# A change to a kernel

A Trainium2 kernel in raw Bass. Each change is traced through the code before it is run; then its result is given, and at the end why.

## The kernel

This version passes the check below. Parts that the changes do not touch are left out, as marked.

~~~python
from contextlib import ExitStack
import concourse.bass as bass
from concourse import mybir
F32 = mybir.dt.float32
U8 = mybir.dt.uint8
I32 = mybir.dt.int32
U32 = mybir.dt.uint32
ALU = mybir.AluOpType
ACT = mybir.ActivationFunctionType
AX_X = mybir.AxisListType.X
P = 128
D = 128
KT = 4
BLOCK = P * KT
LN_EPS = 1e-5
NEG_SLOPE = 0.2
BIG = 1e30
TINY = 1e-30
SKIP = 1 << 20
# ... lines 20 to 26 stand in the diff
PEEL = 10
RING = 8
EW = 320
class Chain:
    def __init__(self, eng, sem, i, per):
        self.eng, self.sem, self.base, self.per, self.k = eng, sem, i * per, per, 0
# ... lines 33 to 38 left out
    def run(self, ins):
        self.need(self.mark(ins))
# ... lines 41 to 46 left out
        self.n, self.i, self.m, self.s2, self.s4, self.t4 = n, i, m, m % 2, m % 4, i + m // 4
class Pass:
# ... lines 49 to 56 left out
    def sb(self, name, shape, dt=F32):
        return self.ctx.enter_context(self.nc.sbuf_tensor(f"{self.name}_{name}", shape, dt))
    def ps(self, name, banks=1):
        return self.ctx.enter_context(self.nc.psum_tensor(f"{self.name}_{name}", [P, 512] if banks == 1 else [P, banks, 512], F32))
    def sem(self, name):
        self.owned.append(self.nc.alloc_semaphore(f"{self.name}_{name}"))
        return self.owned[-1]
    def sems(self, name, n):
        return [self.sem(f"{name}{k}") for k in range(n)]
    def block(self):
        return self.ctx.enter_context(self.nc.Block())
def spread(ap, n):
    return ap.unsqueeze(1).to_broadcast([ap.shape[0], n, ap.shape[1]])
def fan(ap, n):
    return ap.unsqueeze(2).to_broadcast([ap.shape[0], ap.shape[1], n])
# ... lines 72 to 74 left out
def done(eng, sem, b, back=0):
    if not isinstance(b.n, int) or b.n >= back:
        eng.wait_ge(sem, b.n + (1 - back))
def landed(eng, sems, b, back=0, each=16):
    if not isinstance(b.n, int) or b.n >= back:
        eng.wait_ge(sems[b.s4], (b.t4 + (1 if back == 0 else 0)) * each)
# ... lines 81 to 85 left out
def times(eng, steps, n, loop=True):
    steps = [(s[0], s[1], s[2] if len(s) > 2 else n) for s in steps]
    lo, hi = max(lag for _, lag, _ in steps), min(lag + k for _, lag, k in steps)
    lo = max(lo + 4, PEEL)
    rounds = max((hi - lo) // 4, 0) if loop else 0
    def at_time(t, i=None, m=0):
        for step, lag, k in steps:
            if i is not None:
                step(Block(t - lag, i, m - lag))
            elif 0 <= t - lag < k:
                step(Block(t - lag, 0, t - lag))
    for t in range(lo):
        at_time(t)
    if rounds:
        with eng.Fori(0, rounds) as i:
            for u in range(4):
                at_time(i * 4 + (lo + u), i, lo + u)
    for t in range(lo + rounds * 4, max(lag + k for _, lag, k in steps)):
        at_time(t)
class Kernel:
# ... lines 106 to 109 left out
        self.NBLK = -(-N // BLOCK)
        self.NP = self.NBLK * BLOCK
        self.K = K = C
        self.KG = self.G
# ... lines 114 to 118 left out
    def dense_at(self, ap, n, f0=0, f1=None):
        v = ap[0:self.NP, f0:f1 if f1 else ap.shape[1]]
        return v.rearrange("(b p k) d -> b p k d", p=P, k=KT)[bass.ds(n, 1)].rearrange("b p k d -> (b p) k d")
    def slot_at(self, ap, base, n, f1=None):
        v = ap[base:base + self.ND, 0:f1 if f1 else ap.shape[1]]
        return v.rearrange("(b p k) d -> b p k d", p=P, k=KT)[bass.ds(n, 1)].rearrange("b p k d -> (b p) k d")
    def build(self):
        nc, C, K, NP, ND, HALF, KG = self.nc, self.C, self.K, self.NP, self.ND, self.HALF, self.KG
        self.rec_s = self.dram("records", (1 + ND + 1, REC))
        self.rec_d = self.rec_s[1:1 + ND]
        self.same_d = self.dram("same_as_before", (ND,), U8)
# ... lines 130 to 136 stand in the diff
        self.n0 = self.dram("n0_rows", (NP + ND, D))
        self.oh_d = self.dram("kinds", (8, ND))
# ... lines 139 to 141 left out
        self.st = [self.dram(f"sage_rows{l}", (NP + ND, D)) for l in range(3)]
# ... lines 143 to 145 left out
        with ExitStack() as ctx:
            def keep(name, shape, dt=F32):
                return ctx.enter_context(nc.sbuf_tensor(name, shape, dt))
# ... lines 149 to 161 left out
            with ExitStack() as gat:
                self.rend = gat.enter_context(nc.sbuf_tensor("rend", [P, K], F32))
                self.asad = gat.enter_context(nc.sbuf_tensor("asad", [P, K, 2], F32))
                self.prev01 = gat.enter_context(nc.sbuf_tensor("prev01", [HALF, 2, P], F32))
                self.head01 = gat.enter_context(nc.sbuf_tensor("head01", [HALF, 2, P], F32))
                self.next01 = gat.enter_context(nc.sbuf_tensor("next01", [HALF, 2, P], F32))
                self.carry01 = gat.enter_context(nc.sbuf_tensor("carry01", [HALF, 2, P], F32))
                self.pen_row = gat.enter_context(nc.sbuf_tensor("pen_row", [1, 2, K], F32))
# ... lines 170 to 175 stand in the diff
                    self.mapv = early.enter_context(nc.sbuf_tensor("mapv", [P, KG, KT, 4], F32))
                    self.records()
# ... lines 178 to 182 left out
                self.H = gat.enter_context(nc.sbuf_tensor("H", [P, K, T0W], F32))
# ... lines 184 to 211 left out
    def run(self, name, *makers):
        with Pass(self.nc, name) as q:
            self.run_in(q, *[m(q) for m in makers])
# ... lines 215 to 238 left out
    def records(self):
        a, C, G, K, NP, rec_s, ident = self.a, self.C, self.G, self.K, self.NP, self.rec_s, self.ident
        ND = self.ND
        NJ = NP // P
        with Pass(self.nc, "rec") as q:
# ... lines 244 to 259 left out
            tr, tk, dm, dk = (q.sem(n) for n in ("edges_turned", "edges_kept", "dots_made", "dots_kept"))
            snz, snr, mpz, mpr, recz, recr, st_ = (q.sem(n) for n in ("ends_zeroed", "ends_ready", "map_zeroed", "map_ready", "rec_zeroed", "rec_ready", "stored"))
# ... lines 262 to 264 left out
            def _(sp):
# ... lines 266 to 271 left out
                def load(b):
                    done(sp, tr, b, 4)
                    sp.dma_start(ea[:, b.s4, :, :], e_v[bass.ds(b.n, 1)].rearrange("g p k d -> (g p) k d")).then_inc(eld[b.s4], 16)
                times(sp, [(load, 0)], G)
                sp.wait_ge(recr, 1)
                sp.dma_start(self.rec_d.rearrange("(c p) w -> p c w", p=P), rec[:, :, :]).then_inc(st_, 16)
                sp.wait_ge(st_, 16 * 4)
# ... lines 279 to 285 stand in the diff
                act.wait_ge(wt, 1)
                act.activation(weT[:, :, :].rearrange("p l d -> p (l d)"), psw[:, :], ACT.Copy).then_inc(wtk, 1)
                def keep_edges(b):
                    done(act, tr, b)
                    done(act, dm, b, 2)
                    act.activation(eaT[:, b.s2, :], psE[b.s2][:, :], ACT.Copy).then_inc(tk, 1)
                times(act, [(keep_edges, 0)], G)
            @block.gpsimd
            def _(pool):
                pool.memset(ident[:, :], 0.0).then_inc(idr, 1)
# ... lines 296 to 299 left out
                pool.iota(self_map[:, :, 0], [[1, NJ]], base=0, channel_multiplier=NJ, allow_small_or_imprecise_dtypes=True).then_inc(mpr, 1)
# ... lines 301 to 355 left out
    def order(self):
        a, C, G, ident, rec_d = self.a, self.C, self.G, self.ident, self.rec_d
# ... lines 358 to 371 left out
            row = q.sb("row", [P, BLOCK])
            before = q.sb("before", [P, BLOCK])
# ... lines 374 to 466 left out
    def graph(self):
        K, KG, HALF, ND, ident, rec_s = self.K, self.KG, self.HALF, self.ND, self.ident, self.rec_s
        RW = P + 2
        with Pass(self.nc, "graph") as q:
            rl = q.sb("rl", [HALF, 2, RW, REC])
            d = q.sb("d", [HALF, 2, RW])
            before = q.sb("before", [HALF, 2, P], U8)
# ... lines 474 to 548 left out
            def _(v):
# ... lines 550 to 564 left out
                v.sem_inc(fr, 1)
# ... lines 566 to 576 left out
                    last = v.tensor_tensor_scan(flat(F[:, f]), flat(self.prev01[:, :, :]), flat(val[:, f]), 0.0, ALU.mult, ALU.add)
                st.run(last)
                st.run(v.drain())
# ... lines 580 to 586 stand in the diff
                v.sem_inc(fk, 1)
                v.wait_ge(et, 1)
                v.memset(crow[:, :, 0:1], 0.0)
# ... lines 590 to 599 left out
                v.sem_inc(cr, 1)
# ... lines 601 to 613 left out
                v.sem_inc(fr, 1)
# ... lines 615 to 620 left out
                v.sem_inc(tmr, 1)
                v.tensor_copy(self.shareD[:, :], pf[2][:, 0:K])
    def weights(self):
        a, ident, Wg, cg = self.a, self.ident, self.Wg, self.cg
        with Pass(self.nc, "prep") as q:
            W = q.sb("W", [P, 4, D])
            WT = q.sb("WT", [P, 4, D])
            Wt = q.sb("Wt", [P, 4, TW])
            att = q.sb("att", [P, 4, 2])
# ... lines 630 to 635 stand in the diff
            block = q.block()
            @block.sync
            def _(sp):
                sp.dma_start(W[:, :, :], a["L0_gnn_W"].rearrange("l i o -> i l o")).then_inc(ld, 16)
                sp.dma_start(att[:, :, :], a["L0_att_cols"].rearrange("l o t -> o l t")).then_inc(ld, 16)
                sp.dma_start(ln[:, :, :], a["L0_ln_cols"].rearrange("l o t -> o l t")).then_inc(ld, 16)
                for l in range(4):
                    sp.dma_start(brow[:, l, :], a["L0_gnn_bias"][l].partition_broadcast(P)).then_inc(ld, 16)
                sp.dma_start(self.b3[:, :], a["L0_gnn_ln_beta"][3].partition_broadcast(P)).then_inc(ld, 16)
                sp.dma_start(self.g3[:, :], a["L0_gnn_ln_gamma"][3].partition_broadcast(P)).then_inc(ld, 16)
# ... lines 646 to 661 left out
            def _(act):
                act.wait_ge(tr, 1)
                act.activation(WT[:, :, :].rearrange("p l d -> p (l d)"), pt[:, :], ACT.Copy).then_inc(tk, 1)
            @block.vector
            def _(v):
# ... lines 667 to 671 left out
                st.run(v.tensor_reduce(mean[:, 1, :], brow[:, :, :], AX_X, ALU.add))
                st.run(v.drain())
                st.run(v.tensor_scalar(mean[:, :, :], mean[:, :, :], -1.0 / D, None, ALU.mult))
# ... lines 675 to 680 stand in the diff
                st.run(v.tensor_copy(Wt[:, :, AS:AD + 1], pa[:, 0:8].rearrange("p (l t) -> p l t", t=2)))
                st.run(v.drain())
                v.sem_inc(fr, 1)
                v.tensor_copy(Wg[:, 0, :], Wt[:, 0, :])
                for l in range(1, 4):
                    v.tensor_scalar(Wg[:, l, :], Wt[:, l, :], ln[:, l - 1, 0:1], None, ALU.mult)
                v.wait_ge(cm, 1)
# ... lines 688 to 722 stand in the diff
                bound = pool.to_reg(NP * 2 * T0W // 4 - 1)
                pool.wait_ge(ir, 1)
                for c in range(K):
                    if c >= RING:
                        pool.wait_ge(placed[c % RING], c // RING * 16)
                    pool.indirect_dma_start(pieces, bass.IndirectOffsetOnAxis(mput[:, c:c + 1], 0), self.mapv[:, c // KT, c % KT, :], None,
                                            bounds_check=bound, oob_is_err=False).then_inc(placed[c % RING], 16)
                for j in range(RING):
                    pool.wait_ge(placed[j], len(range(j, K, RING)) * 16)
            @block.tensor
            def _(pe):
                def turn(b):
# ... lines 735 to 741 stand in the diff
                    done(pe, om, b, 2)
                    for k in range(KT):
                        mm = pe.matmul(pM[b.s2][:, k // 2, (k % 2) * TW:(k % 2 + 1) * TW], xT[:, b.s2, k * P:(k + 1) * P], self.Wg[:, 0, :], start=True, stop=True)
# ... lines 745 to 747 left out
            def _(act):
                def keep(b):
                    done(act, tr, b)
                    done(act, mm_, b, 2)
                    act.activation(xT[:, b.s2, :], pT[b.s2][:, :], ACT.Copy).then_inc(tk, 1)
# ... lines 753 to 772 stand in the diff
        xin = q.sems("x_in", 4)
        gr, va, bs, ag, s2, rr2, gate, nb, nm = (q.sem(n) for n in ("gamma_done", "x_added", "stats_made", "aggregated", "deviation2_ready",
                                                                 "scale2_ready", "gate", "shift_ready", "normed"))
        return e, xin, gr, va, bs, ag, s2, rr2, gate, nb, nm
    def end_steps(self, parts, y_of, rr, y_ready, r_ready, x_at, stored, gamma_row):
        e, xin, gr, va, bs, ag, s2, rr2, gate, nb, nm = parts
        def load_x(sp):
            def step(b):
                done(sp, va, b, 4)
                sp.dma_start(e["xx"][:, b.s4], x_at(b.n)).then_inc(xin[b.s4], 16)
            return step
        def gamma(v):
# ... lines 785 to 795 left out
        def add_x(v):
            def step(b):
                done(v, gr, b)
                landed(v, xin, b)
                v.tensor_tensor(e["v"][:, b.s4], e["v"][:, b.s4], e["xx"][:, b.s4], ALU.add).then_inc(va, 1)
            return step
        def stats(v):
# ... lines 803 to 808 left out
        def aggregate(v):
# ... lines 810 to 817 left out
        def deviation2(act):
            def step(b):
                done(act, ag, b)
                done(act, rr2, b, 2)
                act.activation(e["sd2"][:, b.s2, :], e["mv"][:, b.s4, :, 1], ACT.Sqrt, bias=self.eps_c[:, 0:1]).then_inc(s2, 1)
            return step
        def scale2(v):
            def step(b):
                done(v, s2, b)
                done(v, nm, b, 4)
                v.reciprocal(e["r2"][:, b.s4, :], e["sd2"][:, b.s2, :]).then_inc(rr2, 1)
            return step
        def shift(v):
# ... lines 831 to 834 left out
        def norm(act):
            o = e.get("o", e["v"])
            def step(b):
                done(act, nb, b)
                if o is not e["v"] and stored:
                    landed(act, stored, b, 4)
                for k in range(KT):
                    last = act.activation(o[:, b.s4, k, :], e["v"][:, b.s4, k, :], ACT.Identity, scale=e["r2"][:, b.s4, k:k + 1], bias=e["nb"][:, b.s4, k:k + 1])
                last.then_inc(nm, 1)
            return step
        return {f.__name__: f for f in (load_x, gamma, add_x, stats, aggregate, deviation2, scale2, shift, norm)}
    def soft(self, l):
        K, HALF, ident, H = self.K, self.HALF, self.ident, self.H
# ... lines 848 to 962 left out
    def slots(self, l):
        K, KG, NP, ND, ident, H = self.K, self.KG, self.NP, self.ND, self.ident, self.H
# ... lines 965 to 971 stand in the diff
            pT = [q.ps(f"T{j}") for j in range(2)]
            pS = q.ps("S")
            hin, stored = q.sems("rows_in", 4), q.sems("stored", 4)
            ow, um, tr, scn, sq, ssm, vr, sdm, rrd = (q.sem(n) for n in ("own_weighed", "weighed", "turned", "summed", "squares_made", "squares_summed",
# ... lines 976 to 985 stand in the diff
                wm, rsc, om, ac = (q.sem(n) for n in ("product_made", "scaled", "result_ready", "heads_kept"))
            block = q.block()
            here, base = (self.d0, 0) if l == 0 else (self.tab[l], NP)
            @block.sync
            def _(sp):
                def load(b):
                    done(sp, um, b, 4)
                    sp.dma_start(hs[:, b.s4], self.slot_at(here, base, b.n, D)).then_inc(hin[b.s4], 16)
# ... lines 994 to 1004 stand in the diff
            def _(pe):
                def turn(b):
# ... lines 1007 to 1013 stand in the diff
                    done(pe, vr, b, 1)
                    for k in range(KT):
                        mm = pe.matmul(pS[:, k:k + 1], sqT[:, b.s2, k * P:(k + 1) * P], self.ones[:, :], start=True, stop=True)
                    mm.then_inc(ssm, 1)
                def product(b):
                    done(pe, scn, b)
                    done(pe, rsc, b, 2)
                    for k in range(KT):
                        mm = pe.matmul(pM[b.s2][:, k // 2, (k % 2) * TW:(k % 2 + 1) * TW], yT[:, b.s4, k * P:(k + 1) * P], self.Wg[:, l + 1, :], start=True, stop=True)
# ... lines 1023 to 1031 stand in the diff
            def _(act):
                def own(b):
                    landed(act, hin, b)
# ... lines 1035 to 1037 left out
                def square(b):
                    done(act, scn, b)
                    done(act, ssm, b, 2)
                    act.activation(sqT[:, b.s2, :], yT[:, b.s4, :], ACT.Square, scale=D ** -0.5).then_inc(sq, 1)
                def deviation(b):
                    done(act, vr, b)
                    done(act, rrd, b, 4)
                    act.activation(sd[:, b.s4, :], ve[:, b.s4, :], ACT.Sqrt).then_inc(sdm, 1)
                def scaled(b):
# ... lines 1047 to 1050 left out
                    for k in range(KT):
                        last = act.activation(res[:, b.s4, k, :], pM[b.s2][:, k // 2, (k % 2) * TW:(k % 2 + 1) * TW], ACT.Copy, scale=rr[:, b.s4, k:k + 1])
                    last.then_inc(rsc, 1)
# ... lines 1054 to 1068 stand in the diff
                    done(v, tr, b)
                    done(v, scn, b, 1)
                    done(v, yr if end else wm, b, 4)
                    done(v, sq, b, 4)
                    first = isinstance(b.n, int) and b.n == 0
                    v.tensor_tensor_scan(yT[:, b.s4, :], self.same[:, bass.ds(b.n * BLOCK, BLOCK)], pT[b.s2][:, :],
                                         0.0 if first else yT[:, (b.m - 1) % 4, BLOCK - 1:BLOCK], ALU.mult, ALU.add).then_inc(scn, 1)
                def variance(b):
                    done(v, ssm, b)
                    done(v, sdm, b, 4)
# ... lines 1079 to 1092 stand in the diff
        keep = self.keep
        self.cvec = keep("cvec", [P, D])
        self.Ws, self.Wn = keep("Ws", [P, 3, D]), keep("Wn", [P, 3, D])
        self.sb = keep("sage_b", [P, 3])
        self.Wl = keep("Wl", [P, 2 * D])
        self.nak = keep("nak", [P, self.NBLK * KT])
    def plain_constants(self):
        a, ND, nc, ident = self.a, self.ND, self.nc, self.ident
        with Pass(nc, "plain") as q:
# ... lines 1102 to 1108 left out
            ld, ch, vr, sr, tr, st_ = (q.sem(n) for n in ("loaded", "steps", "variance_ready", "deviation_ready", "rows_ready", "stored"))
# ... lines 1110 to 1134 left out
            def _(v):
                st = Chain(v, ch, 0, 100)
                v.wait_ge(ld, 16 * N_LD)
                def centre(x, to):
                    st.run(v.tensor_reduce(to, x, AX_X, ALU.add))
                    st.run(v.tensor_scalar(to, to, -1.0 / D, None, ALU.mult))
                    return fan(to, D)
# ... lines 1142 to 1173 left out
    def constants(self):
        a, K, NP, ND, nc, keep = self.a, self.K, self.NP, self.ND, self.nc, self.keep
# ... lines 1176 to 1224 left out
                def centre(x, to):
                    st.run(v.tensor_reduce(to, x, AX_X, ALU.add))
                    st.run(v.tensor_scalar(to, to, -1.0 / D, None, ALU.mult))
                    return fan(to, D)
# ... lines 1229 to 1238 left out
        a, KG, ident = self.a, self.KG, self.ident
# ... lines 1240 to 1250 left out
            gate, tr, tk, hm, hk, wm, um = (q.sem(n) for n in ("gate", "turned", "turned_kept", "hidden_made", "hidden_kept", "weights_made", "result_ready"))
# ... lines 1252 to 1343 left out
        self.kn, self.l, self.last = kn, l, l == 2
# ... lines 1345 to 1350 left out
        self.junk = q.sb("junk", [P, KT, D])
        self.ss, self.sd, self.rr = (q.sb(n, [P, 4, KT]) for n in ("ss", "sd", "rr"))
        self.pt = [q.ps(f"t{j}") for j in range(2)]
        self.pw = [q.ps(f"w{j}") for j in range(2)]
        self.gin, self.ohin, self.pin = (q.sems(n, 4) for n in ("rows_in", "kinds_in", "before_in"))
        if l < 2:
            self.stored, self.ystored = q.sems("stored", 4), q.sems("y_stored", 4)
        (self.mtm, self.mtk, self.scn, self.wm, self.scd, self.pb, self.ym, self.sq, self.sdm, self.rrd) = (
            q.sem(n) for n in ("messages_made", "messages_kept", "summed", "product_made", "means_ready", "bias_added", "mixed",
                               "squares_made", "deviation_ready", "scale_ready"))
# ... lines 1361 to 1367 left out
            self.res = q.sb("res", [P, 4, KT, D])
# ... lines 1369 to 1371 left out
                q.sem(n) for n in ("store_gate", "x_beta", "out_turned", "out_kept", "rows_made", "rows_kept"))
        else:
            self.u = q.sb("u", [P, 4, KT, D])
            self.un, self.um = q.sem("normed"), q.sem("result_ready")
    def sync(self, sp):
        kn, l = self.kn, self.l
# ... lines 1378 to 1383 left out
        def load_x(b):
            done(sp, self.parts[3], b, 4)
            sp.dma_start(self.parts[0]["xx"][:, b.s4], kn.slot_at(kn.n0, kn.NP, b.n)).then_inc(self.parts[1][b.s4], 16)
# ... lines 1387 to 1405 left out
        kn, l = self.kn, self.l
# ... lines 1407 to 1416 left out
        kn, l = self.kn, self.l
# ... lines 1418 to 1446 left out
        kn, l = self.kn, self.l
# ... lines 1448 to 1473 left out
        def norm(b):
            done(act, self.ntr, b, 4)
            self.e["norm"](act)(b)
# ... lines 1477 to 1490 left out
        kn, l = self.kn, self.l
# ... lines 1492 to 1508 left out
        def norm(b):
            done(v, self.rrd, b)
            landed(v, self.stored, b, 4)
            for k in range(KT):
                last = v.scalar_tensor_tensor(self.u[:, b.s4, k, :], self.y[:, b.s4, k, :], self.rr[:, b.s4, k:k + 1], kn.lw[:, l, :], ALU.mult, ALU.mult)
            last.then_inc(self.un, 1)
# ... lines 1515 to 1521 left out
        def add_x(b):
            done(v, self.xb, b)
            self.e["add_x"](v)(b)
# ... lines 1525 to 1531 left out
        self.kn, self.l, self.last = kn, l, l == 2
# ... lines 1533 to 1538 left out
        self.res = q.sb("res", [P, 4, KT, D])
        self.pt = [q.ps(f"t{j}") for j in range(2)]
        self.po = q.ps("o")
        self.gin, self.hin, self.stored, self.tstored = (q.sems(n, 4) for n in ("rows_in", "own_in", "stored", "turned_stored"))
        self.shin = None if l else q.sems("shares_in", 4)
        (self.tr, self.scn, self.shr, self.ownm, self.zm, self.tk, self.rm, self.rk) = (
            q.sem(n) for n in ("turned", "summed", "means_ready", "own_made", "mixed", "result_kept", "rows_made", "rows_kept"))
# ... lines 1546 to 1559 left out
        kn, l = self.kn, self.l
# ... lines 1561 to 1585 left out
        kn = self.kn
# ... lines 1587 to 1595 left out
        kn, l = self.kn, self.l
# ... lines 1597 to 1635 left out
        kn, l = self.kn, self.l
# ... lines 1637 to 1675 left out
        kn, l = self.kn, self.l
# ... lines 1677 to 1718 left out
        self.kn = kn
# ... lines 1720 to 1727 left out
        self.junk = q.sb("junk", [P, KT, D])
        self.ss, self.sd, self.rr = (q.sb(n, [P, 4, KT]) for n in ("ss", "sd", "rr"))
        self.pt = q.ps("t", 2)
        self.pw = [q.ps(f"w{j}", 2) for j in range(2)]
        self.gin, self.stored = q.sems("rows_in", 4), q.sems("placed", 4)
        self.uin, self.bin_ = q.sems("weights_in", 2), q.sems("base_in", 2)
        (self.a1, self.mm, self.tr, self.scn, self.wm, self.alm, self.vm, self.sq, self.sdm, self.rrd, self.om) = (
            q.sem(n) for n in ("dots_ready", "messages_ready", "turned", "summed", "product_made", "alpha_ready",
                               "mixed", "squares_made", "deviation_ready", "scale_ready", "result_ready"))
    def sync(self, sp):
        kn = self.kn
# ... lines 1739 to 1746 left out
        kn = self.kn
# ... lines 1748 to 1770 left out
        kn = self.kn
# ... lines 1772 to 1788 left out
        kn = self.kn
# ... lines 1790 to 1802 left out
        kn = self.kn
# ... lines 1804 to 1842 left out
        def norm(b):
            done(v, self.rrd, b)
            v.tensor_tensor(self.v[:, b.s4], self.v[:, b.s4], fan(self.rr[:, b.s4, :], D), ALU.mult).then_inc(self.om, 1)
        return [(alpha, 5), (scale, 7), (run_sums, 3), (mix, 5), (norm, 7), (dots, 1), (messages, 1)]
class Logits:
    def __init__(self, kn, q, l, banks=None):
        self.kn, self.l = kn, l
        HALF, K = kn.HALF, kn.K
# ... lines 1851 to 1860 left out
    def tensor(self, pe):
        kn, HALF, ident, pA, pB = self.kn, self.kn.HALF, self.kn.ident, self.pA, self.pB
# ... lines 1863 to 1880 left out
        kn, K, HALF, pA, pB = self.kn, self.kn.K, self.kn.HALF, self.pA, self.pB
        flat = lambda ap: ap.rearrange("r g p -> r (g p)")
        lt, ends, crow, ccol, adm, erow = self.lt, self.ends, self.crow, self.ccol, self.adm, self.erow
        st = Chain(v, self.ch, 0, 20)
# ... lines 1885 to 1905 left out
def gather_rows(kn, pool, got, table, index, rows, width, before=()):
    K, bound = kn.K, pool.to_reg(rows - 1)
    for c in range(K):
# ... lines 1909 to 1911 left out
        if c >= RING:
            pool.wait_ge(got[c % RING], c // RING * 16)
        pool.indirect_dma_start(kn.H[:, c, 0:width], None, table, bass.IndirectOffsetOnAxis(index[:, c:c + 1], 0),
                                bounds_check=bound, oob_is_err=False).then_inc(got[c % RING], 16)
    for j in range(RING):
        pool.wait_ge(got[j], len(range(j, K, RING)) * 16)
class FirstRows(Stream):
    def __init__(self, kn, q):
        self.kn = kn
        self.dg = kn.H[:, kn.K - 8 * KT:kn.K, :].rearrange("p c w -> p (c w)").rearrange("p (r k w) -> p r k w", r=4, k=KT)
        self.attr = kn.lt[:, :, :].rearrange("p o k -> p (o k)").rearrange("p (k o) -> p k o", o=2)
        self.dgot, self.dput, self.got = q.sems("slot_rows_in", 4), q.sems("slot_rows_stored", 4), q.sems("edge_rows_in", RING)
        self.logits = Logits(kn, q, 0)
    def sync(self, sp):
        kn, dg = self.kn, self.dg
# ... lines 1927 to 1935 stand in the diff
        kn = self.kn
        last_row = pool.to_reg(kn.NP - 1)
        for g in range(kn.KG):
            if g >= 4:
                pool.wait_ge(self.dput[g % 4], g // 4 * 64)
# ... lines 1941 to 1959 left out
        self.kn, self.l = kn, l
# ... lines 1961 to 1966 left out
        kn = self.kn
# ... lines 1968 to 1976 left out
class PlainLayers(Stream):
# ... lines 1978 to 1980 left out
        self.kn = kn
        self.hx = q.sb("hx", [P, 4, KT, D])
        self.res = {l: q.sb(f"res{l}", [P, 4, KT, TW]) for l in (1, 2, 3)}
        self.sqr = {l: q.sb(f"sq{l}", [P, KT, D]) for l in (1, 2, 3)}
        self.hT = {l: q.sb(f"hT{l}", [P, 2, BLOCK]) for l in (1, 2, 3)}
        self.ss, self.sd, self.rr = ({l: q.sb(f"{n}{l}", [P, 4, KT]) for l in (1, 2, 3)} for n in ("ss", "sd", "rr"))
        self.pT = [q.ps(f"T{j}") for j in range(2)]
        self.pM = [q.ps(f"M{j}", 2) for j in range(2)]
        self.hin = q.sems("rows_in", 4)
        self.stored = {l: q.sems(f"stored{l}_", 4) for l in (1, 2, 3)}
        self.tr, self.tk, self.pm, self.om, self.sq, self.sm, self.sdm, self.rrd = (
            {l: q.sem(f"{n}{l}") for l in (1, 2, 3)} for n in ("turned", "turned_kept", "product_made", "result_ready", "squares_made", "sums_ready",
                                                               "deviation_ready", "scale_ready"))
# ... lines 1994 to 2003 left out
    def bank_free(self, pe, sems, b, j):
        turn, e = b.n + self.WORK[j][1], j - 2
        while True:
            l, behind = self.WORK[e % 3]
            n = turn + e // 3 - behind
            if not isinstance(n, int) or 0 <= n < self.kn.NBLK:
                pe.wait_ge(sems[l], n + 1)
# ... lines 2011 to 2021 left out
    def ends(self):
        return [(bare, 0, self.kn.NBLK), (bare, 10, self.kn.NBLK)]
    def sync(self, sp):
        kn = self.kn
# ... lines 2026 to 2032 stand in the diff
        return [(load, 0, kn.NBLK)] + self.each(store, 2) + self.ends()
    def stores_landed(self, sp):
        for l in (1, 2, 3):
            all_landed(sp, self.stored[l], self.kn.NBLK)
    def tensor(self, pe):
        kn = self.kn
        def turn(b, l, j):
# ... lines 2040 to 2043 left out
            mm.then_inc(self.tr[l], 1)
# ... lines 2045 to 2054 left out
        kn = self.kn
# ... lines 2056 to 2076 left out
    def vector(self, v):
        kn = self.kn
# ... lines 2079 to 2083 left out
        def scale(b, l, j):
# ... lines 2085 to 2102 left out
        self.kn, self.lo, self.n = kn, lo, n
        t = lambda name, ring: q.sb(f"pl_{name}", [P, ring, KT, D])
        self.hx, self.xx, self.n0, self.u = t("h", 4), t("x", 4), t("n0", 4), t("u", 2)
# ... lines 2106 to 2108 left out
        self.st = [t(f"s{j}", 2) for j in range(3)]
        self.base, self.f = t("base", 4), t("f", 2)
        self.bn, self.mv = q.sb("pl_bn", [P, 2, KT, 6]), q.sb("pl_mv", [P, 4, KT, 2])
        (self.ss3, self.sd3, self.rr3, self.sd2, self.rr2, self.nb, self.ssu, self.sdu, self.rru, self.sdz, self.rrz, self.nar, self.epz, self.ssb, self.sdo, self.rro) = (
            q.sb(f"pl_{name}", [P, 4, KT]) for name in ("ss3", "sd3", "rr3", "sd2", "rr2", "nb", "ssu", "sdu", "rru", "sdz", "rrz", "nar", "epz", "ssb", "sdo", "rro"))
        self.pt, self.ph, self.pr, self.pz, self.pzr, self.p1, self.p2, self.pS = (q.ps(f"pl_p_{name}") for name in ("t", "h", "r", "z", "zr", "1", "2", "S"))
        self.hin, self.xin, self.nst, self.ost = (q.sems(f"pl_{name}", 4) for name in ("rows_in", "x_in", "n0_stored", "out_stored"))
# ... lines 2116 to 2140 left out
        def load_x(b):
            done(sp, self.on_normed, b, 4)
            sp.dma_start(self.xx[:, b.s4], self.rows(kn.t0w, b, XB, XB + D)).then_inc(self.xin[b.s4], 16)
# ... lines 2144 to 2223 left out
        def deviation2(b):
            done(act, self.on_aggregated, b)
            done(act, self.on_scale2, b, 4)
            act.activation(self.sd2[:, b.s4, :], self.mv[:, b.s4, :, 1], ACT.Sqrt, bias=eps).then_inc(self.on_deviation2, 1)
        def norm(b):
            done(act, self.on_shift, b)
            done(act, self.on_added, b, 4)
            landed(act, self.nst, b, 4)
            for k in range(KT):
                last = act.activation(self.n0[:, b.s4, k, :], self.xx[:, b.s4, k, :], ACT.Identity, scale=self.rr2[:, b.s4, k:k + 1], bias=self.nb[:, b.s4, k:k + 1])
            last.then_inc(self.on_normed, 1)
# ... lines 2235 to 2306 left out
        def add_x(b):
            done(v, self.on_gamma, b)
            landed(v, self.xin, b)
            v.tensor_tensor(self.xx[:, b.s4], self.xx[:, b.s4], self.hx[:, b.s4], ALU.add).then_inc(self.on_added_x, 1)
# ... lines 2311 to 2323 left out
        def scale2(b):
            done(v, self.on_deviation2, b)
            done(v, self.on_normed, b, 4)
            v.reciprocal(self.rr2[:, b.s4, :], self.sd2[:, b.s4, :]).then_inc(self.on_scale2, 1)
# ... lines 2328 to 2388 left out
def kernel(**inputs):
# ... lines 2390 to 2394 left out
    N, E = t["x"].shape[0], t["src"].shape[0]
    C = -(-E // BLOCK) * KT
# ... lines 2397 to 2457 left out
~~~

## The check

Each version is built for the chip and then run in the instruction-level simulator with its race detector on. The run must end, and the outputs must be finite and agree with the reference within bounds. A version can fail by a data race, a semaphore race, a deadlock, NaN or inf, wrong values, a read of memory that it has not written, or a refusal by the build. The simulator fills memory that was never written with NaN and refuses most reads of bytes that still belong to an earlier tile.

## Change 1, to the kernel above

~~~diff
--- before.py
+++ after.py
@@ -20,7 +20,8 @@
 TW = 132
 T0W = 136
 ONE, AS, AD, MAP = 128, 129, 130, 132
-XB, NA = T0W, T0W + D
+XB, NA, GB = 0, D, T0W
+MEAN = 131
 REC = 32
 R_DST, R_SRC, R_TYPE, R_SH, R_LEN, R_TE = 0, 1, 2, 4, 8, 24
 MUL = 32
@@ -130,7 +131,6 @@
         self.ic_d = self.dram("slot_shares", (ND,))
         self.terms_d = self.dram("logit_terms_of_edges", (2, 4, P, K))
         self.t0w = self.dram("gat_rows0", (NP, 2 * T0W))
-        self.t0 = self.t0w[:, 0:T0W]
         self.d0 = self.dram("gat_slots0", (ND, D))
         self.tab = [None] + [self.dram(f"gat_rows{l}", (NP + ND, TW)) for l in range(1, 4)]
         self.xd = self.dram("x_slots", (ND, D))
@@ -170,6 +170,7 @@
                 self.row01 = gat.enter_context(nc.sbuf_tensor("row01", [1, 2, K], F32))
                 self.Wg = gat.enter_context(nc.sbuf_tensor("Wg", [P, 4, TW], F32))
                 self.cg = gat.enter_context(nc.sbuf_tensor("cg", [P, 4, TW], F32))
+                self.Gc = gat.enter_context(nc.sbuf_tensor("Gc", [P, D], F32))
                 self.g3 = gat.enter_context(nc.sbuf_tensor("g3", [P, D], F32))
                 with ExitStack() as early:
                     self.b3 = early.enter_context(nc.sbuf_tensor("b3", [P, D], F32))
@@ -279,7 +280,7 @@
             @block.scalar
             def _(act):
                 act.wait_ge(mpr, 1)
-                act.dma_start(self.t0w.rearrange("(p j) w -> p j w", j=NJ)[:, :, MAP:MAP + 4], self_map[:, :, :]).then_inc(st_, 16)
+                act.dma_start(self.t0w.rearrange("(p j) w -> p j w", j=NJ)[:, :, GB + MAP:GB + MAP + 4], self_map[:, :, :]).then_inc(st_, 16)
                 act.wait_ge(snr, 2)
                 for j, r in enumerate((0, 1 + ND)):
                     act.dma_start(rec_s[r:r + 1], sent[0:1, j, :]).then_inc(st_, 16)
@@ -580,7 +581,7 @@
                 st.run(v.tensor_copy(ends[:, 0:5, :], F[:, :, :, P - 1]))
                 v.sem_inc(er, 1)
                 v.wait_ge(ft, 1)
-                v.tensor_scalar(self.src2_i[:, :], pf[0][:, K:2 * K], 2.0, None, ALU.mult)
+                v.tensor_scalar(self.src2_i[:, :], pf[0][:, K:2 * K], 2.0, 1.0, ALU.mult, ALU.add)
                 v.tensor_copy(self.dst_i[:, :], pf[1][:, 0:K])
                 v.tensor_copy(self.put_i[:, :], pf[1][:, K:2 * K])
                 st.run(v.tensor_copy(self.rend[:, :], pf[2][:, 0:K]))
@@ -630,6 +631,7 @@
             ln = q.sb("ln", [P, 4, 2])
             brow = q.sb("brow", [P, 4, D])
             mean = q.sb("mean", [P, 2, 4])
+            beta_mean = q.sb("beta_mean", [P, 1])
             bfan = q.sb("bfan", [P, 3, P])
             pt, pa, pc = q.ps("t"), q.ps("a"), q.ps("c")
             ld, tr, tk, am, fr, cm, ch = (q.sem(n) for n in ("loaded", "turned", "kept", "att_made", "rows_ready", "const_made", "steps"))
@@ -675,6 +677,12 @@
                 v.tensor_tensor(Wt[:, :, 0:D], W[:, :, :], fan(mean[:, 0, :], D), ALU.add)
                 v.tensor_tensor(cg[:, :, 0:D], brow[:, :, :], fan(mean[:, 1, :], D), ALU.add)
                 v.memset(cg[:, :, ONE:ONE + 1], 1.0)
+                v.memset(Wt[:, 0, MEAN:MEAN + 1], -1.0 / D)
+                st.run(v.tensor_reduce(beta_mean[:, :], self.b3[:, :], AX_X, ALU.add))
+                st.run(v.tensor_scalar(beta_mean[:, :], beta_mean[:, :], -1.0 / D, None, ALU.mult))
+                st.run(v.tensor_scalar(self.b3[:, :], self.b3[:, :], beta_mean[:, 0:1], None, ALU.add))
+                st.run(v.tensor_scalar(self.Gc[:, :], ident[:, :], -1.0 / D, None, ALU.add))
+                st.run(v.tensor_scalar(self.Gc[:, :], self.Gc[:, :], ln[:, 3, 0:1], None, ALU.mult))
                 for l in range(1, 4):
                     v.tensor_copy(bfan[:, l - 1:l, :], fan(ln[:, l - 1, 1:2], P))
                 v.wait_ge(am, 1)
@@ -688,35 +696,31 @@
                 v.tensor_tensor(cg[:, 1:4, :], cg[:, 1:4, :], pc[:, 0:3 * TW].rearrange("p (l w) -> p l w", w=TW), ALU.add)
     def dense0(self):
         a, K, NP, NBLK, ident = self.a, self.K, self.NP, self.NBLK, self.ident
+        FULL = GB + TW
         with Pass(self.nc, "x") as q:
-            x = q.sb("x", [P, 4, KT, T0W])
+            x = q.sb("x", [P, 4, KT, D])
             na = q.sb("na", [P, NBLK * KT])
             xT = q.sb("xT", [P, 2, KT * P])
-            res = q.sb("res", [P, 4, KT, TW])
+            row = q.sb("row", [P, 4, KT, FULL])
             mput = q.sb("mput", [P, K], U32)
             pT = [q.ps(f"T{j}") for j in range(2)]
             pM = [q.ps(f"M{j}", 2) for j in range(2)]
-            xin, stored, xstored, placed = q.sems("rows_in", 4), q.sems("stored", 4), q.sems("x_stored", 4), q.sems("map_placed", RING)
+            xin, stored, placed = q.sems("rows_in", 4), q.sems("stored", 4), q.sems("map_placed", RING)
             tr, tk, mm_, om, xm, ir = (q.sem(n) for n in ("turned", "turned_kept", "product_made", "result_ready", "x_ready", "index_ready"))
-            nin, gate = q.sem("attr_in"), q.sem("store_gate")
+            nin = q.sem("attr_in")
             block = q.block()
             @block.sync
             def _(sp):
                 def load(b):
-                    landed(sp, xstored, b, 4)
-                    sp.dma_start(x[:, b.s4, :, 0:D], self.dense_at(a["x"], b.n)).then_inc(xin[b.s4], 16)
+                    done(sp, xm, b, 4)
+                    sp.dma_start(x[:, b.s4], self.dense_at(a["x"], b.n)).then_inc(xin[b.s4], 16)
                 def store(b):
-                    done(sp, om, b)
-                    sp.sem_inc(gate, 1)
-                    sp.dma_start(self.dense_at(self.t0w, b.n, 0, TW), res[:, b.s4]).then_inc(stored[b.s4], 16)
-                def store_x(b):
                     done(sp, xm, b)
-                    sp.dma_start(self.dense_at(self.t0w, b.n, XB, 2 * T0W), x[:, b.s4]).then_inc(xstored[b.s4], 16)
+                    sp.dma_start(self.dense_at(self.t0w, b.n, 0, FULL), row[:, b.s4]).then_inc(stored[b.s4], 16)
                 sp.dma_start(na[:, :], a["node_vec1"]).then_inc(nin, 16)
-                times(sp, [(load, 0), (store_x, 1), (store, 3)], NBLK)
-                for s in (stored, xstored):
-                    for j in range(4):
-                        sp.wait_ge(s[j], len(range(j, NBLK, 4)) * 16)
+                times(sp, [(load, 0), (store, 4)], NBLK)
+                for j in range(4):
+                    sp.wait_ge(stored[j], len(range(j, NBLK, 4)) * 16)
             @block.gpsimd
             def _(pool):
                 pieces = self.t0w.rearrange("n (q w) -> (n q) w", w=4)
@@ -735,7 +739,7 @@
                     landed(pe, xin, b)
                     done(pe, tk, b, 2)
                     for k in range(KT):
-                        mm = pe.transpose(pT[b.s2][:, k * P:(k + 1) * P], x[:, b.s4, k, 0:D], ident[:, :])
+                        mm = pe.transpose(pT[b.s2][:, k * P:(k + 1) * P], x[:, b.s4, k, :], ident[:, :])
                     mm.then_inc(tr, 1)
                 def product(b):
                     done(pe, tk, b)
@@ -753,20 +757,22 @@
                 times(act, [(keep, 0)], NBLK)
             @block.vector
             def _(v):
-                v.tensor_scalar(mput[:, :], self.put_i[:, :], float(2 * T0W // 4), float(MAP // 4), ALU.mult, ALU.add).then_inc(ir, 1)
-                def add_beta(b):
-                    done(v, tr, b)
-                    v.tensor_copy(x[:, b.s4, :, D:T0W], fan(na[:, bass.ds(b.n * KT, KT)], T0W - D))
-                    v.tensor_tensor(x[:, b.s4, :, 0:D], x[:, b.s4, :, 0:D], spread(self.b3[:, :], KT), ALU.add).then_inc(xm, 1)
+                v.tensor_scalar(mput[:, :], self.put_i[:, :], float(2 * T0W // 4), float((GB + MAP) // 4), ALU.mult, ALU.add).then_inc(ir, 1)
                 v.wait_ge(nin, 16)
                 def out(b):
                     done(v, mm_, b)
                     landed(v, stored, b, 4)
                     for h in range(2):
-                        last = v.tensor_tensor(res[:, b.s4, 2 * h:2 * h + 2, :], pM[b.s2][:, h, 0:2 * TW].rearrange("p (k w) -> p k w", k=2),
+                        last = v.tensor_tensor(row[:, b.s4, 2 * h:2 * h + 2, GB:FULL], pM[b.s2][:, h, 0:2 * TW].rearrange("p (k w) -> p k w", k=2),
                                                spread(self.cg[:, 0, :], 2), ALU.add)
                     last.then_inc(om, 1)
-                times(v, [(add_beta, 0), (out, 1)], NBLK)
+                def centre(b):
+                    done(v, om, b)
+                    v.tensor_copy(row[:, b.s4, :, NA:GB], fan(na[:, bass.ds(b.n * KT, KT)], GB - NA))
+                    for k in range(KT):
+                        last = v.scalar_tensor_tensor(row[:, b.s4, k, XB:XB + D], x[:, b.s4, k, :], row[:, b.s4, k, GB + MEAN:GB + MEAN + 1], self.b3[:, :], ALU.add, ALU.add)
+                    last.then_inc(xm, 1)
+                times(v, [(centre, 2), (out, 1)], NBLK)
     def end_norm(self, q):
         e = {n: q.sb(n, s) for n, s in (("xx", [P, 4, KT, D]), ("v", [P, 4, KT, D]), ("bn", [P, 2, KT, 6]), ("mv", [P, 4, KT, 2]),
                                         ("sd2", [P, 2, KT]), ("r2", [P, 4, KT]), ("nb", [P, 4, KT]))}
@@ -965,7 +971,8 @@
         end = l == 3
         with Pass(self.nc, f"d{l}") as q:
             hs = q.sb("hs", [P, 4, KT, D])
-            u = q.sb("u", [P, 4, KT, D])
+            RU = 2 if end else 4
+            u = q.sb("u", [P, RU, KT, D])
             yT = q.sb("yT", [P, 4, BLOCK])
             sqT = q.sb("sqT", [P, 2, BLOCK])
             ve, sd, rr = (q.sb(n, [P, 4, KT]) for n in ("ve", "sd", "rr"))
@@ -976,10 +983,10 @@
                                                                         "variance_ready", "deviation_ready", "scale_ready"))
             if end:
                 pY = [q.ps(f"Y{j}") for j in range(2)]
-                yr = q.sem("rows_made")
-                parts = self.end_norm(q)
-                e = self.end_steps(parts, lambda b, k: pY[b.s2][:, k * D:(k + 1) * D], rr, yr, rrd, lambda n: self.slot_at(self.xd, 0, n), stored, self.g3[:, :])
-                gr, nm, e_out = parts[2], parts[-1], parts[0]["v"]
+                xx, vv, n0 = q.sb("xx", [P, 4, KT, D]), q.sb("vv", [P, 4, KT, D]), q.sb("n0", [P, 4, KT, D])
+                ss2, sd2, r2 = (q.sb(n, [P, 4, KT]) for n in ("ss2", "sd2", "r2"))
+                xin = q.sems("x_in", 4)
+                yr, va, sq2, s2, rr2, nm = (q.sem(n) for n in ("rows_made", "x_added", "squares2_made", "deviation2_ready", "scale2_ready", "normed"))
             else:
                 res = q.sb("res", [P, 4, KT, TW])
                 pM = [q.ps(f"M{j}", 2) for j in range(2)]
@@ -994,11 +1001,14 @@
                 def store(b):
                     if end:
                         done(sp, nm, b)
-                        sp.dma_start(self.slot_at(self.n0, NP, b.n), e_out[:, b.s4]).then_inc(stored[b.s4], 16)
+                        sp.dma_start(self.slot_at(self.n0, NP, b.n), n0[:, b.s4]).then_inc(stored[b.s4], 16)
                     else:
                         done(sp, om, b)
                         sp.dma_start(self.slot_at(self.tab[l + 1], NP, b.n), res[:, b.s4]).then_inc(stored[b.s4], 16)
-                times(sp, [(load, 0), (store, 13), (e["load_x"](sp), 7)] if end else [(load, 0), (store, 11)], KG)
+                def load_x(b):
+                    done(sp, sq2, b, 4)
+                    sp.dma_start(xx[:, b.s4], self.slot_at(self.xd, 0, b.n)).then_inc(xin[b.s4], 16)
+                times(sp, [(load, 0), (store, 12), (load_x, 5)] if end else [(load, 0), (store, 11)], KG)
                 for j in range(4):
                     sp.wait_ge(stored[j], len(range(j, KG, 4)) * 16)
             @block.tensor
@@ -1007,7 +1017,7 @@
                     done(pe, um, b)
                     done(pe, scn, b, 2)
                     for k in range(KT):
-                        mm = pe.transpose(pT[b.s2][:, k * P:(k + 1) * P], u[:, b.s4, k, :], ident[:, :])
+                        mm = pe.transpose(pT[b.s2][:, k * P:(k + 1) * P], u[:, b.m % RU, k, :], ident[:, :])
                     mm.then_inc(tr, 1)
                 def sum_squares(b):
                     done(pe, sq, b)
@@ -1023,9 +1033,9 @@
                     mm.then_inc(wm, 1)
                 def rows(b):
                     done(pe, scn, b)
-                    done(pe, gr, b, 2)
+                    done(pe, va, b, 2)
                     for k in range(KT):
-                        mm = pe.transpose(pY[b.s2][:, k * P:(k + 1) * P], yT[:, b.s4, k * P:(k + 1) * P], ident[:, :])
+                        mm = pe.matmul(pY[b.s2][:, k * P:(k + 1) * P], yT[:, b.s4, k * P:(k + 1) * P], self.Gc[:, :], start=True, stop=True)
                     mm.then_inc(yr, 1)
                 times(pe, [(sum_squares, 5), (turn, 2), (rows if end else product, 5)], KG)
             @block.scalar
@@ -1054,15 +1064,31 @@
                 def heads(b):
                     done(act, om, b)
                     act.activation(self.asad[:, bass.ds(b.n * KT, KT), :], res[:, b.s4, :, AS:AD + 1], ACT.Copy).then_inc(ac, 1)
+                def square2(b):
+                    done(act, va, b)
+                    done(act, s2, b, 4)
+                    for k in range(KT):
+                        last = act.activation(xx[:, b.s4, k, :], vv[:, b.s4, k, :], ACT.Square, scale=D ** -0.5, accum_out=ss2[:, b.s4, k:k + 1])
+                    last.then_inc(sq2, 1)
+                def deviation2(b):
+                    done(act, sq2, b)
+                    done(act, rr2, b, 4)
+                    act.activation(sd2[:, b.s4, :], ss2[:, b.s4, :], ACT.Sqrt, bias=self.eps_c[:, 0:1]).then_inc(s2, 1)
+                def norm(b):
+                    done(act, rr2, b)
+                    landed(act, stored, b, 4)
+                    for k in range(KT):
+                        last = act.activation(n0[:, b.s4, k, :], vv[:, b.s4, k, :], ACT.Copy, scale=r2[:, b.s4, k:k + 1])
+                    last.then_inc(nm, 1)
                 core = [(deviation, 6), (square, 4), (own, 0)]
-                times(act, core + ([(e["deviation2"](act), 8), (e["norm"](act), 9)] if end else [(scaled, 6), (heads, 7)]), KG)
+                times(act, core + ([(deviation2, 9), (square2, 8), (norm, 10)] if end else [(scaled, 6), (heads, 7)]), KG)
             @block.vector
             def _(v):
                 def weigh(b):
                     done(v, ow, b)
-                    done(v, tr, b, 4)
+                    done(v, tr, b, RU)
                     for k in range(KT):
-                        last = v.scalar_tensor_tensor(u[:, b.s4, k, :], H[:, bass.ds(b.n * KT + k, 1), 0:D].rearrange("p o w -> p (o w)"),
+                        last = v.scalar_tensor_tensor(u[:, b.m % RU, k, :], H[:, bass.ds(b.n * KT + k, 1), 0:D].rearrange("p o w -> p (o w)"),
                                                       self.pw[:, bass.ds(b.n * KT + k, 1)], hs[:, b.s4, k, :], ALU.mult, ALU.add)
                     last.then_inc(um, 1)
                 def run_sums(b):
@@ -1079,14 +1105,25 @@
                     v.tensor_tensor(ve[:, b.s4, :], pS[:, 0:KT], self.te2[:, bass.ds(b.n * KT, KT)], ALU.add).then_inc(vr, 1)
                 def scale(b):
                     done(v, sdm, b)
-                    done(v, gr if end else rsc, b, 4)
+                    done(v, va if end else rsc, b, 4)
                     v.reciprocal(rr[:, b.s4, :], sd[:, b.s4, :]).then_inc(rrd, 1)
                 def out(b):
                     done(v, rsc, b)
                     v.tensor_tensor(res[:, b.s4], res[:, b.s4], spread(self.cg[:, l + 1, :], KT), ALU.add).then_inc(om, 1)
+                def add_x(b):
+                    done(v, yr, b)
+                    done(v, rrd, b)
+                    landed(v, xin, b)
+                    done(v, nm, b, 4)
+                    for k in range(KT):
+                        last = v.scalar_tensor_tensor(vv[:, b.s4, k, :], pY[b.s2][:, k * D:(k + 1) * D], rr[:, b.s4, k:k + 1], xx[:, b.s4, k, :], ALU.mult, ALU.add)
+                    last.then_inc(va, 1)
+                def scale2(b):
+                    done(v, s2, b)
+                    done(v, nm, b, 4)
+                    v.reciprocal(r2[:, b.s4, :], sd2[:, b.s4, :]).then_inc(rr2, 1)
                 if end:
-                    times(v, [(e["scale2"](v), 9), (e["aggregate"](v), 8), (e["shift"](v), 9), (e["gamma"](v), 7), (run_sums, 3), (e["add_x"](v), 7), (scale, 6),
-                              (weigh, 1), (e["stats"](v), 7), (variance, 5)], KG)
+                    times(v, [(scale2, 9), (add_x, 7), (run_sums, 3), (scale, 6), (weigh, 1), (variance, 5)], KG)
                 else:
                     times(v, [(out, 7), (run_sums, 3), (scale, 6), (weigh, 1), (variance, 5)], KG)
     def plain_tiles(self):
@@ -1927,9 +1964,9 @@
         self.logits.sync(sp)
         def store_slots(g):
             sp.wait_ge(self.dgot[g.s4], (g.t4 + 1) * 16 * KT)
-            sp.dma_start(kn.slot_at(kn.d0, 0, g.n), dg[:, g.s4, :, 0:D]).then_inc(self.dput[g.s4], 16)
+            sp.dma_start(kn.slot_at(kn.d0, 0, g.n), dg[:, g.s4, :, GB:GB + D]).then_inc(self.dput[g.s4], 16)
             sp.dma_start(kn.slot_at(kn.xd, 0, g.n), dg[:, g.s4, :, XB:XB + D]).then_inc(self.dput[g.s4], 16)
-            sp.dma_start(kn.asad[:, bass.ds(g.n * KT, KT), :], dg[:, g.s4, :, AS:AD + 1]).then_inc(self.dput[g.s4], 16)
+            sp.dma_start(kn.asad[:, bass.ds(g.n * KT, KT), :], dg[:, g.s4, :, GB + AS:GB + AD + 1]).then_inc(self.dput[g.s4], 16)
             sp.dma_start(self.attr[:, bass.ds(g.n * KT, KT), :], dg[:, g.s4, :, NA:NA + 2]).then_inc(self.dput[g.s4], 16)
         return [(store_slots, 1, kn.KG)]
     def gpsimd(self, pool):
@@ -2026,7 +2063,7 @@
         def load(b):
             done(sp, self.sq[1], b, 4)
             done(sp, self.tr[1], b, 4)
-            sp.dma_start(self.hx[:, b.s4], kn.dense_at(kn.t0w, b.n, 0, D)).then_inc(self.hin[b.s4], 16)
+            sp.dma_start(self.hx[:, b.s4], kn.dense_at(kn.t0w, b.n, GB, GB + D)).then_inc(self.hin[b.s4], 16)
         def store(b, l, j):
             done(sp, self.om[l], b)
             sp.dma_start(kn.dense_at(kn.tab[l], b.n), self.res[l][:, b.s4]).then_inc(self.stored[l][b.s4], 16)
~~~

### Trace

1. Hunks in order.
- Constants: XB=0, NA=128, GB=136, new MEAN=131.
- `self.t0` is removed. `self.Gc` [P,128] (512 B) is added.
- `records`: the map DMA goes to GB+MAP.
- `graph`: src2 becomes 2s+1.
- `weights`: Wt column 131, `beta_mean`, in-place `b3`, `Gc`.
- `dense0`: a `row` tile of 268 columns replaces `res`; steps `centre` and `out`; semaphore `gate` and the `xstored` ring are gone.
- `slots`: `u` ring RU=2 at the end layer; a new tail with xx, vv, n0, ss2, sd2, r2 and semaphores va, sq2, s2, rr2, nm; transposes into pY become matmuls.
- `store_slots` and the `PlainLayers` load use GB offsets.

2. Row layout. A row of `t0w` has 2*136=272 columns. `FULL = GB + TW` = 268. The centred x takes 0:128, `na` 128:136, the product 136:268, and the map 268:272. Half-row 2s+1 starts at 136, so a gathered T0W row again has its features at 0 and its map at 132. `mput` = 68*put + 404/4-... needs correct arithmetic, taken up next.

3. GB+MAP = 136+132 = 268, and 268/4 = 67; a row has 68 pieces, so the piece is 68*put+67, the last of its row. The largest is 68*NP-1, which equals `bound`. The dense store covers 0:268 only, so the indirect writes to 268:272 are disjoint from it. `self_map` lands there in an earlier pass, waited by `sp.wait_ge(st_, 16 * 4)`.

4. Do other readers still see the old halves? `dg` is 8*KT chunks viewed as r=4, k=KT, so w=272, a full row. `store_slots` takes GB:GB+128, XB:XB+128, 265:267 and 128:130, and stays at four DMAs, 64 per turn. The `PlainLayers` load takes 136:264. The call of `gather_rows` with its bound and any use of `self.t0` is left out. The old index 2s only fits the half-row view of `t0w`, where 2s+1 stays below 2*NP.

5. Weights. Is `b3` loaded before the new reduce? The DMA is on `ld` with the others; the vector wait is left out. The DMAs on one semaphore finish in no order, so only a full count would protect even W and brow. The new steps: reduce, scale by -1/D, add to b3, `Gc = ident - 1/D`, then times `ln[:, 3, 0:1]`; each goes through `st.run`, which waits on its own increment. The Trainium skill (VectorE) warns that a same-engine read after write is stale without a semaphore; every dependent pair here has one. `memset(Wt[:, 0, MEAN...])` carries no increment, but the later `st.run(v.drain())` stands before `v.tensor_copy(Wg[:, 0, :], Wt[:, 0, :])`. The later copy into Wt covers columns 129:131, so it leaves 131 alone.

6. Value of column 131. Wg[:,0,131] = -1/128 gives -mean(x) in the product. `out` adds cg[:,0,131]; its fill is left out, but the old `out` already read and stored that column, and printed writes cover 0:128 and ONE. A zero fill is the consistent reading. `centre` makes (x - mean x) + (beta - mean beta).

7. `dense0` vector order. At time t: centre(t-2), out(t-1). At t=2: centre(0) waits om>=1, made at t=1 by out(0). This wait orders the MEAN write before its pointer read. centre's last op increments xm; the `tensor_copy` of na writes before it in the strict FIFO. Slot reuse: out(4) waits stored[0]>=16, and centre(4) runs after it, so both parts of slot 0 are free. Is x freed too early without xstored? load(4) waits xm>=1; xm(0) follows om, mm_, tk and tr of block 0, so the PE transposes have finished as well.

8. `dense0` deadlock. SP at t=4: load(4) waits xm(0), vector time 2; then store(0). SP at t=8: load(8) waits xm(4), whose out(4) needs store(0), issued at 4. Middle trip t=20: load(20) waits xm(16), whose out(16) needs store(12), issued at SP time 16. The loop starts at lo=10, where store has n=6. The last store is at NBLK+3, and final waits cover each ring slot. pM remains freed by om back 2.

9. `slots` l=3, RU=2. weigh(b) waits tr(b-2), issued on PE at time b, while weigh is at b+1. turn(b-2) needs um(b-2) at vector b-1 and scn(b-4) at b-1. `b.m % 2` keeps parity as the loop advances by 4. Run: b=0 slot 0, b=1 slot 1, b=2 waits tr>=1. For l<3, RU=4 repeats the old ring.

10. New tail, who waits for whom.
- add_x(b) at b+7: yr(b) PE b+5, rrd(b) vector b+6, xin(b) SP b+5, nm(b-4) ACT b+6.
- square2(b) at b+8: va(b).
- deviation2(b) at b+9: sq2(b).
- scale2(b), first on vector at b+9: s2(b) on ACT b+9. ACT needs vr(b+3) and scn(b+5) from vector b+8 first, both earlier. No cycle.
- norm(b) at b+10: rr2(b), and stored(b-4), issued at SP b+8.
- rows(b) at PE b+5: va(b-2), vector b+5, which needs only yr(b-2) from PE b+3.
- load_x(b) at SP b+5: sq2(b-4), ACT b+4.
- store(b) at SP b+12: nm(b), ACT b+10. All advance.

11. Overwrites in the tail. square2 dumps into xx[b.s4]: its reader add_x(b) finished, since va was waited, and load_x(b+4) waits sq2(b). vv(b+4) waits nm(b), which follows rr2, s2 and sq2 of b. ss2 is guarded by s2 back 4, sd2 by rr2 back 4, r2 by nm back 4, n0 by stored, rr by `va` back 4, yT by `yr` and `sq` back 4, pY by va back 2. Each reader of a slot is inside its guard.

12. Algebra. pY[p,j] = sum_i yT[i,p]*gamma_i*(delta_ij - 1/128): gamma*y minus its mean. Times rr per row, plus a centred xx, gives a zero-mean vv, so the mean square is the variance. Square with scale D**-0.5 and `accum_out` yields it; Sqrt with eps, reciprocal, and Copy with a scale finish the norm. The plain path recomputes its mean from `bn`/`mv`, so a shifted x does not alter it.

13. Legality and space. add_x has one PSUM input; matmul output is 128 columns in one bank; all pointer scalars are [P,1] at partition 0. PSUM at l=3: 2+1+2 banks. SBUF at l=3: +24576 for three tiles, -16384, -4096 for u, -480 and +192 for small tiles, +512 for Gc: about 4.2 KiB more. `dense0` grows 8 KiB before H is allocated. K is not printed, so no total forms.

14. Forecast: no fault follows from the printed lines. The riskiest new access is `centre` reading row[..., MEAN] and releasing x through xm; `done(v, om, b)` and the om-mm_-tk-tr chain close it. What remains open is the left-out `ld` wait, the fill of cg column 131 and the space total. A pass is expected.

Verdict before the run: it passes the check (chance of passing: 79 in 100).

### Result

The version passed the check. It also gave the right result on a Trainium2 chip.

## Why change 1 passed

A near version deadlocked:

~~~text
DeadlockException: Deadlock detected!
simulate(): machine quiescent with 32 timeline(s) still parked — deadlock:
  core 0 I-23069: parked on SemWait { wait: SyncWait { sync_type: semaphore, id: 126, ant_name: Some("d3_normed"), wait_mode: sem_ge_imm, wait_value: Some(1), wait_reg: None }, receive_overhead_ns: 0 }
  core 0 I-23376: parked on SemWait { wait: SyncWait { sync_type: semaphore, id: 122, ant_name: Some("d3_x_added"), wait_mode: sem_ge_imm, wait_value: Some(3), wait_reg: None }, receive_overhead_ns: 29 }
[cut]
~~~

From that version to this one (the hunks that bear on the fault; 4 others are left out):

~~~diff
--- before.py
+++ after.py
@@ -1007,5 +1007,5 @@
                         sp.dma_start(self.slot_at(self.tab[l + 1], NP, b.n), res[:, b.s4]).then_inc(stored[b.s4], 16)
                 def load_x(b):
-                    done(sp, nm, b, 4)
+                    done(sp, sq2, b, 4)
                     sp.dma_start(xx[:, b.s4], self.slot_at(self.xd, 0, b.n)).then_inc(xin[b.s4], 16)
                 times(sp, [(load, 0), (store, 12), (load_x, 5)] if end else [(load, 0), (store, 11)], KG)
@@ -1068,7 +1068,6 @@
                     done(act, va, b)
                     done(act, s2, b, 4)
-                    done(act, sq2, b, 1)
                     for k in range(KT):
-                        last = act.activation(junk[:, k, :], xx[:, b.s4, k, :], ACT.Square, scale=D ** -0.5, accum_out=ss2[:, b.s4, k:k + 1])
+                        last = act.activation(xx[:, b.s4, k, :], vv[:, b.s4, k, :], ACT.Square, scale=D ** -0.5, accum_out=ss2[:, b.s4, k:k + 1])
                     last.then_inc(sq2, 1)
                 def deviation2(b):
@@ -1080,15 +1079,15 @@
                     landed(act, stored, b, 4)
                     for k in range(KT):
-                        last = act.activation(n0[:, b.s4, k, :], xx[:, b.s4, k, :], ACT.Copy, scale=r2[:, b.s4, k:k + 1])
+                        last = act.activation(n0[:, b.s4, k, :], vv[:, b.s4, k, :], ACT.Copy, scale=r2[:, b.s4, k:k + 1])
                     last.then_inc(nm, 1)
                 core = [(deviation, 6), (square, 4), (own, 0)]
-                times(act, core + ([(deviation2, 8), (norm, 9), (square2, 8)] if end else [(scaled, 6), (heads, 7)]), KG)
+                times(act, core + ([(deviation2, 9), (square2, 8), (norm, 10)] if end else [(scaled, 6), (heads, 7)]), KG)
             @block.vector
             def _(v):
                 def weigh(b):
                     done(v, ow, b)
-                    done(v, tr, b, 4)
+                    done(v, tr, b, RU)
                     for k in range(KT):
-                        last = v.scalar_tensor_tensor(u[:, b.s4, k, :], H[:, bass.ds(b.n * KT + k, 1), 0:D].rearrange("p o w -> p (o w)"),
+                        last = v.scalar_tensor_tensor(u[:, b.m % RU, k, :], H[:, bass.ds(b.n * KT + k, 1), 0:D].rearrange("p o w -> p (o w)"),
                                                       self.pw[:, bass.ds(b.n * KT + k, 1)], hs[:, b.s4, k, :], ALU.mult, ALU.add)
                     last.then_inc(um, 1)
~~~

The easiest place to break is the order on the scalar queue. `times` issues the steps of one time in list order. `deviation2(b)` waits for `sq2`, and only `square2(b)` on the same queue increments it. The passing line `(deviation2, 9), (square2, 8), (norm, 10)` puts `square2(0)` at time 8 and `deviation2(0)` at time 9, so its wait is already fed although it stands first in the list.

The near version had `(deviation2, 8), (norm, 9), (square2, 8)`. At time 8, `deviation2(0)` waits for `sq2` >= 1 ahead of the `square2(0)` that would supply it. The scalar queue never moves on, so `s2` stays 0 and the vector queue stops in `scale2(0)` at time 9, before `add_x(2)`. Then `va` stays at 2. The wait of `d3_x_added` for 3 fits `rows(4)`, which has `done(pe, va, b, 2)`. The wait of `d3_normed` for 1 is likely that version's `load_x(4)`, with `done(sp, nm, b, 4)`, at SP time 9. Both are consequences. The message does not print the scalar wait; that comes from the code.

The deciding rule is from the code: a wait whose only increment stands later on the same in-order queue never ends.

The trace in hindsight. The forecast was right. Step 10 decided it: `square2` at b+8, `deviation2` at b+9. It never said that the list puts `deviation2` first, so the lag alone protects it, and step 14 named `centre` as riskiest instead.

Two false statements. Step 2, "404/4": the offset is (136+132)/4 = 67, as step 3 has it. Step 10, "needs only yr(b-2)": `add_x(b-2)` also waits for `rrd`, `xin` and, from block 4 on, `nm`; these still close.

Steps 5, 6 and 13 rested on left-out lines: the `ld` wait, the fill of `cg` column 131, the space total and where `dense0` stands. Step 12's plain path did too. The pass settles these for the tested shapes.

To carry over. When software-pipelined steps are re-lagged or reordered on one queue, check each wait fed by that same queue. For a wait on the same block, the producer needs a smaller lag, or an earlier place in the list at equal lag; a wait with `back` allows the producer's lag to be larger by less than `back`.
